# A change to a kernel

A Trainium2 kernel in raw Bass. Each change is traced through the code before it is run; then its result is given, and at the end why.

## The inputs

From the reference program:

~~~python
kernel_name = 'mk_gnn_preln_d2_gnn_r32_62fa8a'
~~~

The reference program's inputs, by name, type and shape:

~~~text
x: float32 [1250, 128]
src: int32 [20000]
dst: int32 [20000]
edge_attr_4: float32 [20000, 4]
L0_gnn_W: float32 [128, 128]
L0_gnn_b_W: float32 [128]
L0_gnn_a_src: float32 [128]
L0_gnn_a_dst: float32 [128]
L0_gnn_a_b: float32 [1]
L0_gnn_res_W: float32 [128, 128]
L0_gnn_res_b: float32 [128]
L0_gnn_Wi: float32 [384, 128]
L0_gnn_Wh_g: float32 [384, 128]
L0_gnn_bi: float32 [384]
L0_gnn_bh: float32 [384]
L1_gnn_W_edge: float32 [4, 128, 128]
L1_gnn_b_edge: float32 [4, 128]
L1_gnn_W_ih: float32 [384, 128]
L1_gnn_W_hh: float32 [384, 128]
L1_gnn_b_ih: float32 [384]
L1_gnn_b_hh: float32 [384]
~~~

## The kernel

This version passes the check below. Parts that the changes do not touch are left out, as marked.

~~~python
from contextlib import ExitStack
from collections import namedtuple
import numpy as np
import concourse.bass as bass
from concourse import mybir
ALU = mybir.AluOpType
ACT = mybir.ActivationFunctionType
AX = mybir.AxisListType
F32 = mybir.dt.float32
F16 = mybir.dt.float16
BF16 = mybir.dt.bfloat16
F8 = mybir.dt.float8e4
I32 = mybir.dt.int32
U16 = mybir.dt.uint16
P = 128
N = 1250
E = 20000
TYPES = 4
STEPS = 4
NT = -(-N // P)
NP = NT * P
LAST = N - (NT - 1) * P
ET = -(-E // P)
EFULL = E // P
EREST = E - EFULL * P
GROUP = 4
RING = 2 * GROUP
SLOW = 5
LANE_PART = 20
WIN = 64
SUB = WIN // 2
NW = NP // WIN
NS = NP // SUB
ETP = -(-ET // GROUP) * GROUP
assert ETP % LANE_PART == 0 and ETP % SLOW == 0
SLOTS = NW * ETP
CELLS = NT * WIN
HALF = CELLS // 2
CH = 256
NCH = NP // CH
BASE = 16
ROOM = 22627.0
UNIT = 512.0
LOW_NIBBLES = 0x0F0F
READY = 8
SLOPE = 0.2
CEIL = 1e30
EPS = 1e-5
FAR = 1e30
LOWEST = -1e20
PAD_DST = 1 << 13
W_GAT, W_RES, W_GI, W_GH, W_IH, W_HH, W_EDGE, NWT = 0, 1, 2, 5, 8, 11, 14, 18
B_W, A_SRC, A_DST, B_RES, B_GI, B_GH, B_IH, B_HH, B_EDGE, NB = 0, 1, 2, 3, 4, 7, 10, 13, 16, 20
def build(nc, x, src, dst, attr, W, b_W, a_src, a_dst, a_b, res_W, res_b, Wi, Wh_g, bi, bh,
          W_edge, b_edge, W_ih, W_hh, b_ih, b_hh, out):
    with ExitStack() as ctx:
        def sb(name, shape, dt):
            return ctx.enter_context(nc.sbuf_tensor(name, shape, dt))
        def ps(name, shape, dt=F32):
            return ctx.enter_context(nc.psum_tensor(name, shape, dt))
        def sem(name):
            return ctx.enter_context(nc.semaphore(name))
        def sems(tag, names):
            return namedtuple("Semaphores", names)(*(sem(tag + n) for n in names.split()))
        ident = sb("ident", [P, P], F32)
        diff = sb("diff", [P, P], F32)
        ones = sb("ones", [P, P], F32)
        iota = sb("iota", [P, CELLS], F16)
        lanes16 = sb("lanes16", [P, ETP], F16)
        iota_w = sb("iota_w", [P, NS], F32)
        base_w = sb("base_w", [P, NW], F32)
        row_up = sb("row_up", [P, 2], F32)
        row_down = sb("row_down", [P, 2], F32)
        zero16 = sb("zero16", [P, HALF], BF16)
        power = sb("power", [P, NT], F32)
        few = sb("few", [P, 1], F32)
        ident16 = sb("ident16", [P, P], F16)
        a_rows = sb("a_rows", [P, P], F32)
        far = sb("far", [P, 1], F32)
        store = sb("store", [P, ETP * P], BF16)
        used = [0]
        def carve(shape, dt, size):
            lo, n = used[0], size * int(np.prod(shape))
            used[0] += n
            assert used[0] <= 2 * ETP * P
            v = store[:, lo // 2:(lo + n) // 2]
            if dt != BF16:
                v = v.bitcast(dt)
            names = "abcd"[:len(shape)]
            return v.rearrange(f"p ({' '.join(names)}) -> p {' '.join(names)}",
                               **dict(zip(names[1:], shape[1:]))) if len(shape) > 1 else v
# ... lines 92 to 113 left out
        fields = sb("fields", [P, 3, ETP], F32)
        cell_w = sb("cell_w", [P, 2, ETP], F32)
        cell_hot = sb("cell_hot", [P, 6, CELLS], BF16)
        half_hot = cell_hot[:].rearrange("p u c -> p (u c)")[:, 0:RING * HALF].rearrange("p (u c) -> p u c", u=RING)
# ... lines 118 to 123 left out
        excess = sb("excess", [P, NT * P], BF16)
# ... lines 125 to 135 left out
        absent = sb("absent", [P, NT * P], F32)
# ... lines 137 to 198 left out
        psA, psB, psC, psD = (small[:, q] for q in range(4))
        smallf = small[:].rearrange("p b c -> p (b c)")
        bigf = big[:].rearrange("p b c -> p (b c)")
        L = sems("ld_", "attr src dst x w0 w1 w2 w3 w4 w5 w6 bias ab out")
        C = sems("c_", "iota pads const ident ident16 free lane_no")
        S0 = sems("s0_", "chain lane_rows lanes_T lanes16 rows ranks ranks_T best best_T table fields_T fields b_diag "
                  "w_T w_sb bias_sb hn stats var rstd norm lanes "
                  "h_T h_sb b_cols proj_ps proj folded Wh_ps Wh s_ps s_rows s_flat s_dst s_lift")
        E1 = sems("e_", "sq link bound scale bias wide w_T w_sb spread rows_ps rows")
        K = sems("k_", "cellw taken pair slot window evac digits countT absent counted excess rowmax logit "
                 "lmax shift bent exps probs probT probsb agg denom recip attn")
        G = sems("g_", "a_ps aS gates rz z uu vv n dd ee h turn")
        T = sems("t_", "ps full hi lo")
        X = sems("x_", "ps sum stats mv var rstd norm hn hT_ps hT")
        F = sems("f_", "ps out")
        V = sems("v_", "total total_ps verdict general")
        Z = sems("z_", "start weights cells slot pair window counts sums kept biased zero nodes nodes_sb taken")
        block = ctx.enter_context(nc.Block())
        def fwin(f):
            return f.rearrange("p (i d) -> p i d", i=NT)
        def there(n):
            return not isinstance(n, int) or 0 <= n < NT
        def later(n, k=1):
            return not isinstance(n, int) or n >= k
        def edge_tiles(eng, j, ahead):
            word = eng.value_load(table[0:1, j:j + 1], min_val=0, max_val=65536 * (ETP + 1))
            first, second, tiles = eng.snap(word & 255), eng.snap((word >> 8) & 255), eng.snap(word >> 16)
            return (first, second, tiles, ahead), eng.snap(ahead + 2 * tiles)
        def sub_tile(first, k):
            return nc.s_assert_within(first + k, 0, ETP - GROUP, skip_runtime_bounds_check_because=
                                      "first is a tile of edges, and the groups from it on end within ETP")
        def slow_tile(s, J, t):
            return NT + (s * NT + J) * TYPES + t
        def slow_edges(n, half, k, u):
            return (n * 2 + half) * ETP + k * SLOW + u
        def cell_banks(layer, k):
            pair = k % 2 if layer == 1 else (0, 0, 0, 1, 0)[k]
            return ((big[:, 2], big[:, 3]), (psB, psC))[pair]
        def width(layer, c):
            return min(CH, N - c * CH) if layer == 1 else CH
        def nodes_bank(c):
            return big[:, c, 0:CH] if c < 2 else psA[:, 0:CH]
# ... lines 241 to 269 left out
        def _(pool):
            g = nc.gpsimd
            g.memset(dst_r, PAD_DST).then_inc(C.pads, 1)
            g.memset(src_r[:, 1], 0).then_inc(C.pads, 1)
            g.memset(attr_r[:, 1], 0.0).then_inc(C.pads, 1)
            g.memset(xn[:, NT - 1], 0.0).then_inc(C.pads, 1)
            kw = dict(allow_small_or_imprecise_dtypes=True)
            g.iota(diff[:], pattern=[[1, P]], base=0, channel_multiplier=-1, **kw).then_inc(C.iota, 1)
            g.iota(iota_w[:], pattern=[[1, NS]], base=0, channel_multiplier=0, **kw).then_inc(C.iota, 1)
            g.iota(base_w[:], pattern=[[CELLS, NW]], base=0, channel_multiplier=0, **kw).then_inc(C.iota, 1)
            g.iota(row_up[:], pattern=[[P, 2]], base=1, channel_multiplier=1, **kw).then_inc(C.iota, 1)
            g.iota(row_down[:], pattern=[[-P, 2]], base=2 * P, channel_multiplier=-1, **kw).then_inc(C.iota, 1)
            g.iota(iota[:], pattern=[[1, CELLS]], base=0, channel_multiplier=0, **kw).then_inc(C.iota, 1)
            g.memset(zero16[:], 0.0).then_inc(C.const, 1)
            g.memset(power[:], -0.5).then_inc(C.const, 1)
            g.memset(few[:], 1.0 - BASE).then_inc(C.const, 1)
            g.memset(ones[:], 1.0).then_inc(C.const, 1)
            g.memset(Wh[:, :, P:P + 1], 1.0).then_inc(C.const, 1)
            def norm_scale():
                pool.wait_ge(S0.var, 1)
                g.tensor_tensor(rstd[:], var_e[:], power[:], ALU.pow).then_inc(S0.rstd, 1)
# ... lines 291 to 295 left out
            g.tensor_tensor(edge_b[:], be, be, ALU.mult)
            g.tensor_scalar(edge_sq[:], edge_sq[:], 256.0, None, ALU.mult).then_inc(E1.link, 1)
            pool.wait_ge(E1.link, 1)
            g.tensor_tensor(edge_sq[:], edge_sq[:], edge_b[:], ALU.add).then_inc(E1.link, 1)
# ... lines 300 to 303 left out
            pool.wait_ge(E1.link, 4)
            g.tensor_scalar(edge_q[:, 2:3], edge_q[:, 2:3], 1e-30, None, ALU.add).then_inc(E1.link, 1)
            pool.wait_ge(E1.link, 5)
            g.tensor_tensor(edge_q[:, 3:4], edge_q[:, 2:3], power[:, 0:1], ALU.pow).then_inc(E1.bound, 1)
            pool.wait_ge(E1.scale, 1)
            g.tensor_tensor(edge_b[:], be, edge_up[:, 0:1].to_broadcast([P, TYPES]), ALU.mult).then_inc(E1.bias, 1)
            def chunk_scale(y, c):
                i = slice(2 * c, 2 * c + 2)
                pool.wait_ge(X.var, y + 1)
                g.tensor_tensor(rstd[:, i], var_e[:, i], power[:, i], ALU.pow).then_inc(X.rstd, 1)
            def slow_cells(n, J):
                pool.wait_ge(Z.window, 2 * n + 1)
                for half in range(2):
                    last = g.tensor_tensor(cell_w[:, half], fields[:, 2],
                                           base_w[:, bass.ds(2 * J + half, 1)].to_broadcast([P, ETP]), ALU.subtract)
                last.then_inc(Z.cells, 1)
            for c in range(NCH):
                chunk_scale(c, c)
            pool.wait_ge(V.general, 1)
            flag = pool.value_load(general[0:1, 0:1], min_val=0, max_val=1)
            with pool.If(flag):
                with pool.Fori(0, NT) as J:
                    slow_cells(J, J)
                for c in range(NCH):
# ... lines 328 to 333 left out
        def _(act):
# ... lines 335 to 338 left out
            a.dma_start(brow[A_DST:A_DST + 1], a_dst.rearrange("(a d) -> a d", a=1)).then_inc(L.bias, 16)
            a.dma_start(brow[B_RES:B_RES + 1], res_b.rearrange("(a d) -> a d", a=1)).then_inc(L.bias, 16)
            for v, at in ((bi, B_GI), (bh, B_GH), (b_ih, B_IH), (b_hh, B_HH)):
                a.dma_start(brow[at:at + 3], v.rearrange("(a d) -> a d", d=P)).then_inc(L.bias, 16)
            a.dma_start(ab_col[:], a_b.rearrange("(a b) -> a b", a=1).to_broadcast([P, 1])).then_inc(L.ab, 16)
            a.dma_start(wn[:, W_RES], res_W).then_inc(L.w1, 16)
            a.dma_start(brow[B_EDGE:B_EDGE + TYPES], b_edge).then_inc(L.bias, 16)
            for v, at, s in ((Wi, W_GI, L.w2), (Wh_g, W_GH, L.w3)):
                a.dma_start(wn[:, at:at + 3], v.rearrange("(g o) d -> o g d", o=P)).then_inc(s, 16)
            act.wait_ge(C.iota, 6)
            a.copy(lane_no, iota[:, 0:P].unsqueeze(2).to_broadcast([P, P, LANE_PART])).then_inc(C.lane_no, 1)
            act.wait_ge(S0.lanes_T, 1)
            a.copy(lanes16[:], big[:, 3, 0:ETP]).then_inc(S0.lanes16, 1)
            a.copy(fields[:, 0], big[:, 3, 0:ETP])
            act.wait_ge(S0.fields_T, 1)
            a.copy(fields[:, 2], psD[:, 0:ETP]).then_inc(S0.fields, 1)
            a.copy(fields[:, 1], psC[:, 0:ETP]).then_inc(S0.fields, 1)
            def layernorm_relu(tiles):
                for i in tiles:
                    last = a.activation(hn[:, i], xn[:, i], ACT.Relu, bias=nmr[:, i:i + 1],
                                        scale=rstd[:, i:i + 1])
                return last
            def evac(J, half):
                act.wait_ge(K.window, 2 * J + half + 1)
                if J > 0:
                    act.wait_ge(K.digits, J)
                o = packed.rearrange("p (i d) -> p i d", i=NT)[:, :, half * WIN:(half + 1) * WIN]
                a.copy(o.rearrange("p i (b d) -> p b i d", b=2),
                       big[:, 2 * half:2 * half + 2, 0:HALF].rearrange("p b (i d) -> p b i d", d=SUB)
                       ).then_inc(K.evac, 1)
            def absences(n):
                act.wait_ge(K.countT, n + 1)
                if later(n):
                    act.wait_ge(K.exps, n)
                a.activation(absent[:], smallf[:, 0:NP], ACT.Relu, bias=far[:, 0:1], scale=-FAR).then_inc(K.absent, 1)
            def counts_out(n, total=None):
                if later(n):
                    act.wait_ge(K.probs, n)
                a.activation(count[:], smallf[:, 0:NP], ACT.Copy, accum_out=total).then_inc(K.counted, 1)
            def excesses(n):
                act.wait_ge(K.counted, n + 1)
                if n > 0:
                    act.wait_ge(K.excess, n)
                a.activation(excess[:], count[:], ACT.Relu, bias=few[:, 0:1],
                             accum_out=excess_sum[:, n:n + 1]).then_inc(K.excess, 1)
            def exponentials(n):
                act.wait_ge(K.bent, n + 1)
                act.wait_ge(K.shift, n + 1)
                if later(n):
                    act.wait_ge(K.probT, n)
                a.activation(exp_a[:], bent[:], ACT.Exp, bias=shift_col[:, 0:1]).then_inc(K.exps, 1)
            def probs_out(n):
                act.wait_ge(K.probT, n + 1)
                if later(n):
                    act.wait_ge(K.agg, n)
                a.copy(probT[:], smallf[:, 0:NP]).then_inc(K.probsb, 1)
            def attn_out(n, J):
                act.wait_ge(K.recip, n + 1)
                a.activation(attn[:, bass.ds(J, 1)].rearrange("p a d -> p (a d)"), psD[:, 0:P], ACT.Copy,
                             scale=denom_r[:, 0:1]).then_inc(K.attn, 1)
            def turn(J):
                if there(J - 1):
                    evac(J - 1, 1)
                if there(J - 3):
                    probs_out(J - 3)
                if there(J - 4):
                    attn_out(J - 4, J - 4)
                if there(J - 2):
                    exponentials(J - 2)
                if there(J):
                    evac(J, 0)
                if there(J - 1):
                    absences(J - 1)
                    counts_out(J - 1, count_sum[:, J - 1:J])
                    excesses(J - 1)
# ... lines 414 to 468 left out
            def attention_in(g, c):
                act.wait_ge(G.a_ps, g + 1)
                if g >= 2:
                    act.wait_ge(G.gates, g - 1)
                a.activation(aS[:, g % 2], big[:, c % 2, 0:CH], ACT.Identity,
                             bias=bcol[:, B_RES:B_RES + 1]).then_inc(G.aS, 1)
            def cell_gates(layer, g, q, k, w, first=False):
                bank_rz, bank_n = cell_banks(layer, k)
                act.wait_ge(G.gates, g + 1)
                if not first:
                    act.wait_ge(G.ee, g - 1)
                a.activation(rz[:, q, 0, 0:w], bank_rz[:, 0:w], ACT.Tanh, bias=gb[:, layer, 0:1], scale=0.5)
                a.activation(hnb[:, q, 0:w], bank_n[:, CH:CH + w], ACT.Identity, bias=gb[:, layer, 3:4],
                             scale=0.5).then_inc(G.rz, 1)
                a.activation(rz[:, q, 1, 0:w], bank_rz[:, CH:CH + w], ACT.Tanh, bias=gb[:, layer, 1:2],
                             scale=0.5).then_inc(G.z, 1)
            def cell_new(g, q, w, first=False):
                act.wait_ge(G.vv, g + 1)
                if not first:
                    act.wait_ge(G.h, g - 1)
                a.activation(nn[:, q, 0:w], vv[:, q, 0:w], ACT.Tanh).then_inc(G.n, 1)
            def first_gates(c):
                cell_gates(0, c, c % 2, c, CH, c < 2)
            def first_new(c):
                cell_new(c, c % 2, CH, c < 2)
            def second_norm(y, c):
                act.wait_ge(X.norm, y + 1)
                for i in (2 * c, 2 * c + 1):
                    last = a.activation(hn[:, i], x1[:, i], ACT.Relu, bias=nmr[:, i:i + 1], scale=rstd[:, i:i + 1])
                last.then_inc(X.hn, 1)
            def second_h(y, c):
                act.wait_ge(X.hT_ps, y + 1)
                a.copy(h1[:, c * CH:(c + 1) * CH], big[:, c % 2, 0:CH]).then_inc(X.hT, 1)
            def split_hi(s, i):
                act.wait_ge(T.full, NT * s + i + 1)
                a.copy(m16[s % 2][:, i, 0], full[:, i % 2]).then_inc(T.hi, 1)
# ... lines 505 to 552 left out
            def slow_counts(n):
                act.wait_ge(Z.window, 2 * n + 3)
                o = count32.rearrange("p (i d) -> p i d", i=NT)
                for half in range(2):
                    last = a.copy(o[:, :, half * WIN:(half + 1) * WIN].rearrange("p i (b d) -> p b i d", b=2),
                                  big[:, 2 * half:2 * half + 2, 0:HALF].rearrange("p b (i d) -> p b i d", d=SUB))
                last.then_inc(Z.counts, 1)
            def step(s):
                for c in range(NCH):
                    g = NCH * (s + 1) + c
                    cell_gates(1, g, g % 2, g, width(1, c))
                    cell_new(g, g % 2, width(1, c))
                    if s < STEPS - 1:
                        for i in ((), (0, 1), (2, 3, 4, 5), (6, 7), (8, 9))[c]:
                            split_hi(s + 1, i)
            def slow_step(s, parity):
                with act.Fori(0, NT) as J:
                    with act.Fori(0, TYPES) as t:
# ... lines 571 to 573 left out
                        o = sums.rearrange("p t n -> p (t n)")
                        a.copy(o[:, bass.ds(t * NP + J * P, P)], psB[:, 0:P]).then_inc(Z.kept, 1)
                for c in range(NCH):
                    q = (parity + c) % 2
# ... lines 578 to 603 left out
                    step(s)
        @block.vector
        def _(dve):
            v = nc.vector
            n = [0]
            def link(ins):
                n[0] += 1
                ins.then_inc(S0.chain, 1)
                dve.wait_ge(S0.chain, n[0])
            dve.wait_ge(C.iota, 6)
            v.tensor_scalar(ident[:], diff[:], 0.0, None, ALU.is_equal).then_inc(C.ident, 1)
            v.tensor_scalar(ident16[:], diff[:], 0.0, UNIT, ALU.is_equal, ALU.mult).then_inc(C.ident16, 1)
            v.memset(far[:], FAR).then_inc(C.free, 1)
            dve.wait_ge(L.dst, 48)
            v.tensor_scalar(tmp_i[:, 0], dst_r, 5, None, ALU.logical_shift_right)
            link(v.tensor_scalar(tmp_i[:, 1], dst_r, SUB - 1, None, ALU.bitwise_and))
            link(v.tensor_copy(win_r, tmp_i[:, 0]))
            v.tensor_reduce(win_lo[:], win_r, AX.X, ALU.min)
            link(v.tensor_reduce(win_hi[:], win_r, AX.X, ALU.max))
# ... lines 623 to 653 left out
            for i in range(NT):
                last = v.bn_aggr(mv[:, i], stats[:, i])
            last.then_inc(S0.stats, 1)
            def edge_scales():
                dve.wait_ge(E1.bound, 1)
                up, down = edge_up[:].bitcast(I32), edge_down[:, 0:1].bitcast(I32)
                link(v.tensor_scalar(edge_up[:], edge_q[:, 3:4], ROOM, None, ALU.mult))
                link(v.tensor_scalar(up, up, 23, 23, ALU.logical_shift_right, ALU.logical_shift_left))
                v.tensor_scalar(down, up, -1.0, float(263 << 23), ALU.mult, ALU.add).then_inc(E1.scale, 1)
            def window_cells(j, half):
                if j >= 2:
                    dve.wait_ge(K.pair, ends[j - 2])
                v.tensor_scalar(cell_w[:, half], fields[:, 2], -float(CELLS * j), None, ALU.add).then_inc(K.cellw, 1)
            dve.wait_ge(S0.stats, 1)
            v.tensor_scalar(var_e[:], mv[:, :, 1], EPS, None, ALU.add).then_inc(S0.var, 1)
            dve.wait_ge(S0.best_T, 1)
            dve.wait_ge(C.const, 5)
            up, down = (psB[0:1, q * NS:(q + 1) * NS].rearrange("p (w b) -> p w b", b=2) for q in range(2))
            begin, tiles_of, room = rg_f[:, 0], rg_n[:, 0], rg_n[:, 1]
            link(v.tensor_scalar(rg_f[:, 1], down, -1.0, 2.0 * P, ALU.mult, ALU.add))
            link(v.tensor_tensor(begin, rg_f[:, 1], up, ALU.min))
            link(v.tensor_tensor(rg_f[:, 1], up, begin, ALU.subtract))
            link(v.tensor_tensor(rg_n[:, 2], rg_f[:, 1, :, 0], rg_f[:, 1, :, 1], ALU.max))
            link(v.tensor_scalar(rg_i[:, 0], rg_n[:, 2], GROUP - 1.0, None, ALU.add))
            link(v.tensor_scalar(rg_i[:, 1], rg_i[:, 0], 2, None, ALU.logical_shift_right))
            link(v.tensor_scalar(tiles_of, rg_i[:, 1], 1.0, float(GROUP), ALU.max, ALU.mult))
            link(v.tensor_scalar(room, tiles_of, -1.0, float(ETP), ALU.mult, ALU.add))
            link(v.tensor_tensor(begin, begin, room.unsqueeze(2).to_broadcast([1, NW, 2]), ALU.min))
            link(v.scalar_tensor_tensor(rg_n[:, 2], begin[:, :, 1], 256.0, begin[:, :, 0], ALU.mult, ALU.add))
            v.scalar_tensor_tensor(table[:], tiles_of, 65536.0, rg_n[:, 2], ALU.mult, ALU.add).then_inc(S0.table, 1)
            dve.wait_ge(S0.fields, 2)
            window_cells(0, 0)
            window_cells(1, 1)
            dve.wait_ge(S0.rstd, 1)
            v.scalar_tensor_tensor(nmr[:], mv[:, :, 0], -1.0, rstd[:], ALU.mult, ALU.mult).then_inc(S0.norm, 1)
            dve.wait_ge(S0.lanes16, 1)
            dve.wait_ge(C.lane_no, 1)
            for k in range(0, ETP, LANE_PART):
                last = v.tensor_tensor(lane_hot[:, :, k:k + LANE_PART],
                                       lanes16[:, k:k + LANE_PART].unsqueeze(1).to_broadcast([P, P, LANE_PART]),
                                       lane_no[:], ALU.is_equal)
            last.then_inc(S0.lanes, 1)
            def gate_biases():
                dve.wait_ge(S0.bias_sb, 1)
                for l, (gi, gh) in enumerate(((B_GI, B_GH), (B_IH, B_HH))):
                    link(v.tensor_tensor(gb[:, l, 0:2], bcol[:, gi:gi + 2], bcol[:, gh:gh + 2], ALU.add))
                    v.tensor_scalar(gb[:, l, 0:2], gb[:, l, 0:2], 0.5, None, ALU.mult)
                    v.tensor_copy(gb[:, l, 2:3], bcol[:, gi + 2:gi + 3])
                    link(v.tensor_scalar(gb[:, l, 3:4], bcol[:, gh + 2:gh + 3], 0.5, None, ALU.mult))
            def one_hots(j, half, tiles_of):
                first, second, tiles, ahead = tiles_of
                dve.wait_ge(K.cellw, j + 1)
                dve.sem_inc(K.taken, 1)
                with dve.Fori(0, tiles, GROUP) as k:
                    before = dve.snap(ahead + 2 * k)
                    for b, begin in enumerate((first, second)):
                        tile = sub_tile(begin, k)
                        for u in range(0, GROUP, 2):
                            dve.wait_ge(K.slot, before + b * GROUP + u + 2)
                            for q in (u, u + 1):
                                last = v.tensor_scalar(half_hot[:, b * GROUP + q], iota[:, b * HALF:(b + 1) * HALF],
                                                       cell_w[:, half, bass.ds(tile + q, 1)],
                                                       fields[:, 1, bass.ds(tile + q, 1)],
                                                       ALU.is_equal, ALU.mult)
                            last.then_inc(K.pair, 2)
            def read_digits(n):
                dve.wait_ge(K.evac, 2 * n + 2)
                pk = packed.rearrange("p (i d) -> p i d", i=NT)
                v.tensor_scalar(nibbles[:, 0, :, n * P:(n + 1) * P], pk, LOW_NIBBLES, None, ALU.bitwise_and)
                v.tensor_scalar(nibbles[:, 1, :, n * P:(n + 1) * P], pk, 4, LOW_NIBBLES,
                                ALU.logical_shift_right, ALU.bitwise_and).then_inc(K.digits, 1)
            def row_max(n, J):
                dve.wait_ge(K.absent, n + 1)
                if not isinstance(n, int):
                    dve.sem_inc(Z.taken, 1)
                v.tensor_tensor_reduce(masked[:], s_rows[:], absent[:], 1.0, LOWEST, ALU.subtract, ALU.max,
                                       top_col[:, 0:1]).then_inc(K.rowmax, 1)
                dve.wait_ge(K.rowmax, n + 1)
                sd = s_dst[:, bass.ds(J, 1)]
                v.scalar_tensor_tensor(bent[:], masked[:], s_lift[:, bass.ds(J, 1)], s_flat[:], ALU.add,
                                       ALU.max).then_inc(K.bent, 1)
                v.scalar_tensor_tensor(logit_col[:], top_col[:], s_low[:, 0:1], sd, ALU.max, ALU.add).then_inc(K.logit, 1)
                dve.wait_ge(K.logit, n + 1)
                v.scalar_tensor_tensor(lmax_col[:], logit_col[:], SLOPE, logit_col[:], ALU.mult,
                                       ALU.max).then_inc(K.lmax, 1)
                dve.wait_ge(K.lmax, n + 1)
                if later(n):
                    dve.wait_ge(K.exps, n)
                v.scalar_tensor_tensor(shift_col[:], sd, SLOPE, lmax_col[:], ALU.mult,
                                       ALU.subtract).then_inc(K.shift, 1)
            def weigh(n):
                dve.wait_ge(K.exps, n + 1)
                dve.wait_ge(K.counted, n + 1)
                v.scalar_tensor_tensor(exp_a[:], exp_a[:], CEIL, count[:], ALU.min, ALU.mult).then_inc(K.probs, 1)
            def reciprocals(n):
                dve.wait_ge(K.agg, n + 1)
                v.tensor_scalar(denom[:], psD[:, P:P + 1], 1e-30, None, ALU.max).then_inc(K.denom, 1)
                dve.wait_ge(K.denom, n + 1)
                if later(n):
                    dve.wait_ge(K.attn, n)
                v.reciprocal(denom_r[:], denom[:]).then_inc(K.recip, 1)
            def next_range(j):
                if j < NW:
                    ranges[j], ends[j] = edge_tiles(dve, j, ends[j - 1])
            def turn(J):
                if there(J):
                    one_hots(2 * J, 0, ranges[2 * J])
                if there(J - 1):
                    read_digits(J - 1)
                if there(J + 1):
                    window_cells(2 * J + 2, 0)
                if there(J - 2):
                    weigh(J - 2)
                next_range(2 * J + 1)
                next_range(2 * J + 2)
                if there(J):
                    one_hots(2 * J + 1, 1, ranges[2 * J + 1])
                if there(J - 1):
                    row_max(J - 1, J - 1)
                if there(J + 1):
                    window_cells(2 * J + 3, 1)
                if there(J - 3):
                    reciprocals(J - 3)
            dve.wait_ge(S0.table, 1)
            ranges, ends = {}, {-1: 0}
            next_range(0)
            for J in range(NT):
                turn(J)
                if J == 0:
                    gate_biases()
                    dve.wait_ge(S0.s_dst, 1)
                    v.tensor_scalar(s_lift[:], s_dst[:], 1.0 - SLOPE, None, ALU.mult).then_inc(S0.s_lift, 1)
                    dve.wait_ge(S0.s_flat, 1)
                    v.tensor_reduce(s_low[:], s_rows[:], AX.X, ALU.min).then_inc(S0.s_lift, 1)
                    dve.wait_ge(S0.s_lift, 2)
                if J == 1:
                    edge_scales()
            def totals():
                dve.wait_ge(K.counted, NT)
                dve.wait_ge(K.excess, NT)
                v.tensor_reduce(total[:, 0:1], count_sum[:], AX.X, ALU.add)
                v.tensor_reduce(total[:, 1:2], excess_sum[:], AX.X, ALU.add).then_inc(V.total, 1)
            def verdicts():
                dve.wait_ge(V.total_ps, 1)
                v.tensor_scalar(verdict[:, 0:1], psA[0:1, 0:1], float(E), None, ALU.not_equal)
                v.tensor_scalar(verdict[:, 1:2], psA[0:1, 1:2], 0.0, None, ALU.is_gt).then_inc(V.verdict, 1)
                dve.wait_ge(V.verdict, 1)
                v.tensor_tensor(general[:], verdict[:, 0:1], verdict[:, 1:2], ALU.max).then_inc(V.general, 1)
            def cell_front(layer, g, q, k, w, first=False):
                dve.wait_ge(G.rz, g + 1)
                if later(g):
                    dve.wait_ge(G.vv, g)
                v.scalar_tensor_tensor(uu[:, 0:w], rz[:, q, 0, 0:w], 1.0, hnb[:, q, 0:w], ALU.add,
                                       ALU.mult).then_inc(G.uu, 1)
                dve.wait_ge(G.uu, g + 1)
                if not first:
                    dve.wait_ge(G.n, g - 1)
                v.scalar_tensor_tensor(vv[:, q, 0:w], cell_banks(layer, k)[1][:, 0:w], gb[:, layer, 2:3], uu[:, 0:w],
                                       ALU.add, ALU.add).then_inc(G.vv, 1)
            def cell_back(layer, c, g, q, w):
                h = (hT, h1)[layer]
                cs = slice(c * CH, c * CH + w)
                dve.wait_ge(G.n, g + 1)
                v.tensor_tensor(dd[:, 0:w], h[:, cs], nn[:, q, 0:w], ALU.subtract).then_inc(G.dd, 1)
                dve.wait_ge(G.dd, g + 1)
                dve.wait_ge(G.z, g + 1)
                v.scalar_tensor_tensor(ee[:, 0:w], rz[:, q, 1, 0:w], 1.0, dd[:, 0:w], ALU.add,
                                       ALU.mult).then_inc(G.ee, 1)
                dve.wait_ge(G.ee, g + 1)
                v.scalar_tensor_tensor(h1[:, cs], ee[:, 0:w], 0.5, nn[:, q, 0:w], ALU.mult,
                                       ALU.add).then_inc(G.h, 1)
            def first_front(c):
                cell_front(0, c, c % 2, c, CH, c < 2)
            def first_back(c):
                cell_back(0, c, c, c % 2, CH)
            def layer_sum(y, c):
                i = slice(2 * c, 2 * c + 2)
                dve.wait_ge(X.ps, y + 1)
                v.tensor_tensor(x1[:, i], xn[:, i], nodes_bank(c).rearrange("p (i d) -> p i d", d=P),
                                ALU.add).then_inc(X.sum, 1)
                dve.wait_ge(X.sum, y + 1)
                for i in (2 * c, 2 * c + 1):
                    last = v.bn_stats(stats[:, i], x1[:, i])
                last.then_inc(X.stats, 1)
            def variances(y, c):
                dve.wait_ge(X.stats, y + 1)
                for i in (2 * c, 2 * c + 1):
                    last = v.bn_aggr(mv[:, i], stats[:, i])
                last.then_inc(X.mv, 1)
                dve.wait_ge(X.mv, y + 1)
                i = slice(2 * c, 2 * c + 2)
                v.tensor_scalar(var_e[:, i], mv[:, i, 1], EPS, None, ALU.add).then_inc(X.var, 1)
            def second_norm(y, c):
                i = slice(2 * c, 2 * c + 2)
                dve.wait_ge(X.rstd, y + 1)
                v.scalar_tensor_tensor(nmr[:, i], mv[:, i, 0], -1.0, rstd[:, i], ALU.mult, ALU.mult).then_inc(X.norm, 1)
            def features_in(s, i):
                n = NT * s + i
                dve.wait_ge(T.ps, n + 1)
                if n >= 2:
                    dve.wait_ge(T.lo, n - 1)
                v.tensor_tensor(full[:, i % 2], big[:, i % 2], edge_rows[:], ALU.add).then_inc(T.full, 1)
            def split_lo(s, i):
                dve.wait_ge(T.hi, NT * s + i + 1)
                v.tensor_tensor(m16[s % 2][:, i, 1], full[:, i % 2], m16[s % 2][:, i, 0],
                                ALU.subtract).then_inc(T.lo, 1)
# ... lines 860 to 926 left out
            def outputs(c):
                dve.wait_ge(F.ps, c + 1)
                v.tensor_tensor(xn[:, 2 * c:2 * c + 2], x1[:, 2 * c:2 * c + 2],
                                big[:, c % 2, 0:CH].rearrange("p (i d) -> p i d", d=P), ALU.add).then_inc(F.out, 1)
            def messages_in(c, g):
                w = width(1, c)
                dve.wait_ge(G.a_ps, g + 1)
                dve.wait_ge(G.gates, g - 1)
                v.tensor_scalar(aS[:, g % 2, 0:w], (psA, psD)[g % 2][:, 0:w], edge_down[:, 0:1], None,
                                ALU.mult).then_inc(G.aS, 1)
            def step(s):
                g = NCH * (s + 1)
                def front(c):
                    cell_front(1, g + c, (g + c) % 2, g + c, width(1, c))
                def back(c):
                    cell_back(1, c, g + c, (g + c) % 2, width(1, c))
                def features(*tiles):
                    if s < STEPS - 1:
                        for i in tiles:
                            features_in(s + 1, i)
                def splits(*tiles):
                    if s < STEPS - 1:
                        for i in tiles:
                            split_lo(s + 1, i)
                def out_chunk(c):
                    if s == STEPS - 1:
                        outputs(c)
# ... lines 954 to 983 left out
            def slow_messages_in(c, g, q):
                dve.wait_ge(G.a_ps, g + 1)
                dve.wait_ge(G.gates, g - 1)
                v.scalar_tensor_tensor(aS[:, q], psA[:, 0:CH], edge_down[:, 1:2], biasT[:, c * CH:(c + 1) * CH],
                                       ALU.mult, ALU.add).then_inc(G.aS, 1)
# ... lines 989 to 1038 left out
        def _(pe):
# ... lines 1040 to 1059 left out
            def spans():
                for lo in range(0, NP, 512):
                    yield lo, min(NP, lo + 512)
# ... lines 1063 to 1079 left out
            pe.wait_ge(S0.table, 1)
            pe.wait_ge(S0.fields, 2)
            pe.wait_ge(S0.proj, 1)
            pe.wait_ge(S0.hn, 1)
# ... lines 1084 to 1094 left out
            def score_rows():
                pe.wait_ge(S0.Wh, 1)
                pe.wait_ge(S0.s_dst, 1)
                for lo, hi in spans():
                    last = mm(smallf[:, lo:hi], a_rows[:], hT[:, lo:hi], start=True, stop=True)
                last.then_inc(S0.s_ps, 1)
            def window(j, half, tiles_of):
                if later(j, 2):
                    pe.wait_ge(K.evac, j - 1)
                for b in range(2):
                    mm(big[:, 2 * half + b, 0:2], zero16[:, 0:P], zero16[:, 0:2], start=True, stop=False,
                       skip_group_check=True)
                first, second, tiles, ahead = tiles_of
                with pe.Fori(0, tiles, GROUP) as k:
                    before = pe.snap(ahead + 2 * k)
                    for b, begin in enumerate((first, second)):
                        tile = sub_tile(begin, k)
                        for u in range(0, GROUP, 2):
                            pe.wait_ge(K.pair, before + b * GROUP + u + 2)
                            for q in (u, u + 1):
                                last = mm(big[:, 2 * half + b, 0:HALF],
                                          lane_hot[:, :, bass.ds(tile + q, 1)].rearrange("p l a -> p (l a)"),
                                          half_hot[:, b * GROUP + q], start=False, stop=False, skip_group_check=True)
                            last.then_inc(K.slot, 2)
                for b in range(2):
                    last = mm(big[:, 2 * half + b, 0:2], zero16[:, 0:P], zero16[:, 0:2], start=False, stop=True,
                              skip_group_check=True)
                last.then_inc(K.window, 1)
            def count_turn(n):
                pe.wait_ge(K.digits, n + 1)
                if n >= 2:
                    pe.wait_ge(K.probsb, n - 1)
                else:
                    pe.wait_ge(S0.s_rows, 1)
                for i in range(NT):
                    for q in range(TYPES):
                        last = mm(smallf[:, i * P:(i + 1) * P], A8[:, q // 2, i, n * P:(n + 1) * P, q % 2], ident16[:],
                                  start=(q == 0), stop=(q == TYPES - 1), skip_group_check=True)
                last.then_inc(K.countT, 1)
            def prob_turn(n, counted):
                pe.wait_ge(K.probs, n + 1)
                pe.wait_ge(K.absent, counted)
                pe.wait_ge(K.counted, counted)
                for i in range(NT):
                    last = t_.transpose(smallf[:, i * P:(i + 1) * P], exp_a[:, i * P:(i + 1) * P], ident[:])
                last.then_inc(K.probT, 1)
            def aggregate(n):
                pe.wait_ge(K.probsb, n + 1)
                if later(n):
                    pe.wait_ge(K.attn, n)
                for i in range(NT):
                    last = mm(psD[:, 0:P + 1], probT[:, i * P:(i + 1) * P], Wh[:, i], start=(i == 0),
                              stop=(i == NT - 1), skip_group_check=True)
                last.then_inc(K.agg, 1)
            def edge_weights():
                pe.wait_ge(E1.wide, 1)
                for t in range(TYPES):
                    last = t_.transpose(psD[:, t * P:(t + 1) * P], wn[:, W_EDGE + t], ident[:])
                last.then_inc(E1.w_T, 1)
            def edge_biases():
                pe.wait_ge(E1.w_sb, 1)
                pe.wait_ge(E1.spread, 1)
                mm(psD, ones[:], spread.rearrange("p t o -> p (t o)"), start=True, stop=True).then_inc(E1.rows_ps, 1)
            ahead = [0]
            def next_window(j, half):
                tiles_of, ahead[0] = edge_tiles(pe, j, ahead[0])
                window(j, half, tiles_of)
            def turn(J):
                if there(J):
                    next_window(2 * J, 0)
                if J == 0:
                    score_rows()
                if there(J - 1):
                    count_turn(J - 1)
                if there(J - 3):
                    aggregate(J - 3)
                if there(J):
                    next_window(2 * J + 1, 1)
                if there(J - 2):
                    prob_turn(J - 2, min(J, NT))
# ... lines 1175 to 1185 left out
            def gates_h(layer, g, c, k):
                h = (hT, h1)[layer][:, c * CH:c * CH + width(layer, c)]
                wh, w = (W_GH, W_HH)[layer], width(layer, c)
                bank_rz, bank_n = cell_banks(layer, k)
                mm(bank_n[:, CH:CH + w], wT[:, wh + 2], h, start=True, stop=True, skip_group_check=True)
                mm(bank_rz[:, 0:w], wT[:, wh], h, start=True, stop=False, skip_group_check=True)
                mm(bank_rz[:, CH:CH + w], wT[:, wh + 1], h, start=False, stop=False, skip_group_check=True)
            def gates_x(layer, g, c, k, q):
                wx, w = (W_GI, W_IH)[layer], width(layer, c)
                bank_rz, bank_n = cell_banks(layer, k)
                a = aS[:, q, 0:w]
                pe.wait_ge(G.aS, g + 1)
                mm(bank_rz[:, 0:w], wT[:, wx], a, start=False, stop=True, skip_group_check=True)
                mm(bank_n[:, 0:w], wT[:, wx + 2], a, start=True, stop=True, skip_group_check=True)
                mm(bank_rz[:, CH:CH + w], wT[:, wx + 1], a, start=False, stop=True,
                   skip_group_check=True).then_inc(G.gates, 1)
            def cell_free(g):
                pe.wait_ge(G.vv, g + 1)
                pe.wait_ge(G.z, g + 1)
            def residual(c, attended):
                pe.wait_ge(K.attn, attended)
                mm(big[:, c % 2, 0:CH], wT[:, W_RES], hT[:, c * CH:(c + 1) * CH], start=True, stop=False,
                   skip_group_check=True)
                for i in range(2):
                    last = mm(big[:, c % 2, i * P:(i + 1) * P], attn[:, 2 * c + i], ident[:], start=False, stop=(i == 1),
                              skip_group_check=True)
                last.then_inc(G.a_ps, 1)
            def nodes_turn(g, c):
                pe.wait_ge(G.h, g + 1)
                for i in range(2):
                    last = t_.transpose(nodes_bank(c)[:, i * P:(i + 1) * P],
                                        h1[:, c * CH + i * P:c * CH + (i + 1) * P], ident[:])
                last.then_inc(X.ps, 1)
            def hidden_turn(y, c):
                pe.wait_ge(X.hn, y + 1)
                for i in range(2):
                    last = t_.transpose(big[:, c % 2, i * P:(i + 1) * P], hn[:, 2 * c + i], ident[:])
                last.then_inc(X.hT_ps, 1)
            def features(s, i):
                if s == 0:
                    pe.wait_ge(X.hT, i // 2 + 1)
                else:
                    pe.wait_ge(G.h, NCH * s + i // 2 + 1)
                    pe.wait_ge(T.full, NT * s + i - 1)
                mm(big[:, i % 2], h1[:, i * P:(i + 1) * P], wT[:, W_EDGE:NWT].rearrange("p t o -> p (t o)"),
                   start=True, stop=True).then_inc(T.ps, 1)
# ... lines 1232 to 1331 left out
            def slow_count_turn(n, J):
                pe.wait_ge(Z.counts, J + 2)
                pe.wait_ge(K.probsb, n)
                for i in range(NT):
                    last = t_.transpose(smallf[:, i * P:(i + 1) * P], count32[:, i * P:(i + 1) * P], ident[:])
                last.then_inc(K.countT, 1)
            def out_turn(c, g):
                pe.wait_ge(G.h, g + 1)
                for i in range(2):
                    last = t_.transpose(big[:, c % 2, i * P:(i + 1) * P],
                                        h1[:, c * CH + i * P:c * CH + (i + 1) * P], ident[:])
                last.then_inc(F.ps, 1)
# ... lines 1344 to 1346 left out
                def next_features(*tiles):
                    if more:
                        for i in tiles:
                            features(s + 1, i)
                def cells_h(c):
                    cell_free(g + c - 2)
                    gates_h(1, g + c, c, g + c)
                def cells_x(c):
                    gates_x(1, g + c, c, g + c, (g + c) % 2)
                def out_chunk(c):
                    if not more:
                        if c >= 2:
                            pe.wait_ge(F.out, c - 1)
                        out_turn(c, g + c)
# ... lines 1361 to 1467 left out
INPUTS = ["x", "src", "dst", "edge_attr_4", "L0_gnn_W", "L0_gnn_b_W", "L0_gnn_a_src", "L0_gnn_a_dst",
# ... lines 1469 to 1471 left out
def kernel(**inputs):
# ... lines 1473 to 1477 left out
    for name in INPUTS:
        a = np.ascontiguousarray(inputs[name])
        arrays["in_" + name] = a
        args.append(nc.dram_tensor("in_" + name, a.shape, mybir.dt.from_np(a.dtype), kind="ExternalInput").ap())
    o = nc.dram_tensor("out_0", (N, P), F32, kind="ExternalOutput").ap()
# ... lines 1483 to 1485 left out
~~~

## The check

Each version is built for the chip and then run in the instruction-level simulator with its race detector on. The run must end, and the outputs must be finite and agree with the reference within bounds. A version can fail by a data race, a semaphore race, a deadlock, NaN or inf, wrong values, a read of memory that it has not written, or a refusal by the build. The simulator fills memory that was never written with NaN and refuses most reads of bytes that still belong to an earlier tile. The race detector takes semaphore waits and drains, with what follows from them, as order. Queue order serves between TensorE's matmuls and transposes, except in the row-tile case below; on another engine it does not order a compute instruction's write after an earlier compute instruction's read, whatever the distance. It also counts as data races, when nothing orders them, two engines on one PSUM bank and 32-partition quadrant, reads included; two matmuls from different row tiles of one tiling mode into one bank and quadrant; and two Pool instructions in which different Q7 cores both read or both write the same 16 partitions, the cores being counted from each operand's start partition. A wait on an engine's compute instruction covers its earlier compute instructions. Most reads of SBUF or PSUM bytes last written under another tensor's name are refused, padding included.

## Change 1, to the kernel above

~~~diff
--- before.py
+++ after.py
@@ -68,7 +68,8 @@
         iota = sb("iota", [P, CELLS], F16)
         lanes16 = sb("lanes16", [P, ETP], F16)
         iota_w = sb("iota_w", [P, NS], F32)
-        base_w = sb("base_w", [P, NW], F32)
+        base_w = sb("base_w", [P, 2, NW], F32)
+        part = sb("part", [P, 2, 2, GROUP], F32)
         row_up = sb("row_up", [P, 2], F32)
         row_down = sb("row_down", [P, 2], F32)
         zero16 = sb("zero16", [P, HALF], BF16)
@@ -205,7 +206,7 @@
                   "w_T w_sb bias_sb hn stats var rstd norm lanes "
                   "h_T h_sb b_cols proj_ps proj folded Wh_ps Wh s_ps s_rows s_flat s_dst s_lift")
         E1 = sems("e_", "sq link bound scale bias wide w_T w_sb spread rows_ps rows")
-        K = sems("k_", "cellw taken pair slot window evac digits countT absent counted excess rowmax logit "
+        K = sems("k_", "parts taken pair slot window evac digits countT absent counted excess rowmax logit "
                  "lmax shift bent exps probs probT probsb agg denom recip attn")
         G = sems("g_", "a_ps aS gates rz z uu vv n dd ee h turn")
         T = sems("t_", "ps full hi lo")
@@ -276,7 +277,8 @@
             kw = dict(allow_small_or_imprecise_dtypes=True)
             g.iota(diff[:], pattern=[[1, P]], base=0, channel_multiplier=-1, **kw).then_inc(C.iota, 1)
             g.iota(iota_w[:], pattern=[[1, NS]], base=0, channel_multiplier=0, **kw).then_inc(C.iota, 1)
-            g.iota(base_w[:], pattern=[[CELLS, NW]], base=0, channel_multiplier=0, **kw).then_inc(C.iota, 1)
+            g.memset(base_w[:, 0], 0.0).then_inc(C.iota, 1)
+            g.iota(base_w[:, 1], pattern=[[CELLS, NW]], base=0, channel_multiplier=0, **kw).then_inc(C.iota, 1)
             g.iota(row_up[:], pattern=[[P, 2]], base=1, channel_multiplier=1, **kw).then_inc(C.iota, 1)
             g.iota(row_down[:], pattern=[[-P, 2]], base=2 * P, channel_multiplier=-1, **kw).then_inc(C.iota, 1)
             g.iota(iota[:], pattern=[[1, CELLS]], base=0, channel_multiplier=0, **kw).then_inc(C.iota, 1)
@@ -315,7 +317,7 @@
                 pool.wait_ge(Z.window, 2 * n + 1)
                 for half in range(2):
                     last = g.tensor_tensor(cell_w[:, half], fields[:, 2],
-                                           base_w[:, bass.ds(2 * J + half, 1)].to_broadcast([P, ETP]), ALU.subtract)
+                                           base_w[:, 1, bass.ds(2 * J + half, 1)].to_broadcast([P, ETP]), ALU.subtract)
                 last.then_inc(Z.cells, 1)
             for c in range(NCH):
                 chunk_scale(c, c)
@@ -345,7 +347,7 @@
             a.dma_start(brow[B_EDGE:B_EDGE + TYPES], b_edge).then_inc(L.bias, 16)
             for v, at, s in ((Wi, W_GI, L.w2), (Wh_g, W_GH, L.w3)):
                 a.dma_start(wn[:, at:at + 3], v.rearrange("(g o) d -> o g d", o=P)).then_inc(s, 16)
-            act.wait_ge(C.iota, 6)
+            act.wait_ge(C.iota, 7)
             a.copy(lane_no, iota[:, 0:P].unsqueeze(2).to_broadcast([P, P, LANE_PART])).then_inc(C.lane_no, 1)
             act.wait_ge(S0.lanes_T, 1)
             a.copy(lanes16[:], big[:, 3, 0:ETP]).then_inc(S0.lanes16, 1)
@@ -610,7 +612,7 @@
                 n[0] += 1
                 ins.then_inc(S0.chain, 1)
                 dve.wait_ge(S0.chain, n[0])
-            dve.wait_ge(C.iota, 6)
+            dve.wait_ge(C.iota, 7)
             v.tensor_scalar(ident[:], diff[:], 0.0, None, ALU.is_equal).then_inc(C.ident, 1)
             v.tensor_scalar(ident16[:], diff[:], 0.0, UNIT, ALU.is_equal, ALU.mult).then_inc(C.ident16, 1)
             v.memset(far[:], FAR).then_inc(C.free, 1)
@@ -660,10 +662,6 @@
                 link(v.tensor_scalar(edge_up[:], edge_q[:, 3:4], ROOM, None, ALU.mult))
                 link(v.tensor_scalar(up, up, 23, 23, ALU.logical_shift_right, ALU.logical_shift_left))
                 v.tensor_scalar(down, up, -1.0, float(263 << 23), ALU.mult, ALU.add).then_inc(E1.scale, 1)
-            def window_cells(j, half):
-                if j >= 2:
-                    dve.wait_ge(K.pair, ends[j - 2])
-                v.tensor_scalar(cell_w[:, half], fields[:, 2], -float(CELLS * j), None, ALU.add).then_inc(K.cellw, 1)
             dve.wait_ge(S0.stats, 1)
             v.tensor_scalar(var_e[:], mv[:, :, 1], EPS, None, ALU.add).then_inc(S0.var, 1)
             dve.wait_ge(S0.best_T, 1)
@@ -682,8 +680,6 @@
             link(v.scalar_tensor_tensor(rg_n[:, 2], begin[:, :, 1], 256.0, begin[:, :, 0], ALU.mult, ALU.add))
             v.scalar_tensor_tensor(table[:], tiles_of, 65536.0, rg_n[:, 2], ALU.mult, ALU.add).then_inc(S0.table, 1)
             dve.wait_ge(S0.fields, 2)
-            window_cells(0, 0)
-            window_cells(1, 1)
             dve.wait_ge(S0.rstd, 1)
             v.scalar_tensor_tensor(nmr[:], mv[:, :, 0], -1.0, rstd[:], ALU.mult, ALU.mult).then_inc(S0.norm, 1)
             dve.wait_ge(S0.lanes16, 1)
@@ -702,20 +698,23 @@
                     link(v.tensor_scalar(gb[:, l, 3:4], bcol[:, gh + 2:gh + 3], 0.5, None, ALU.mult))
             def one_hots(j, half, tiles_of):
                 first, second, tiles, ahead = tiles_of
-                dve.wait_ge(K.cellw, j + 1)
                 dve.sem_inc(K.taken, 1)
+                base = base_w[:, :, j:j + 1].to_broadcast([P, 2, GROUP])
                 with dve.Fori(0, tiles, GROUP) as k:
-                    before = dve.snap(ahead + 2 * k)
+                    done = [dve.snap(ahead + 2 * k + (b + 1) * GROUP) for b in range(2)]
                     for b, begin in enumerate((first, second)):
-                        tile = sub_tile(begin, k)
-                        for u in range(0, GROUP, 2):
-                            dve.wait_ge(K.slot, before + b * GROUP + u + 2)
-                            for q in (u, u + 1):
-                                last = v.tensor_scalar(half_hot[:, b * GROUP + q], iota[:, b * HALF:(b + 1) * HALF],
-                                                       cell_w[:, half, bass.ds(tile + q, 1)],
-                                                       fields[:, 1, bass.ds(tile + q, 1)],
-                                                       ALU.is_equal, ALU.mult)
-                            last.then_inc(K.pair, 2)
+                        dve.wait_ge(K.pair, done[b])
+                        v.tensor_tensor(part[:, b], fields[:, 1:3, bass.ds(sub_tile(begin, k), GROUP)], base,
+                                        ALU.subtract).then_inc(K.parts, GROUP)
+                    for b in range(2):
+                        dve.wait_ge(K.parts, done[b])
+                        dve.wait_ge(K.slot, done[b])
+                        for u in range(GROUP):
+                            last = v.tensor_scalar(half_hot[:, b * GROUP + u], iota[:, b * HALF:(b + 1) * HALF],
+                                                   part[:, b, 1, u:u + 1], part[:, b, 0, u:u + 1],
+                                                   ALU.is_equal, ALU.mult)
+                            if u % 2:
+                                last.then_inc(K.pair, 2)
             def read_digits(n):
                 dve.wait_ge(K.evac, 2 * n + 2)
                 pk = packed.rearrange("p (i d) -> p i d", i=NT)
@@ -760,8 +759,6 @@
                     one_hots(2 * J, 0, ranges[2 * J])
                 if there(J - 1):
                     read_digits(J - 1)
-                if there(J + 1):
-                    window_cells(2 * J + 2, 0)
                 if there(J - 2):
                     weigh(J - 2)
                 next_range(2 * J + 1)
@@ -770,12 +767,11 @@
                     one_hots(2 * J + 1, 1, ranges[2 * J + 1])
                 if there(J - 1):
                     row_max(J - 1, J - 1)
-                if there(J + 1):
-                    window_cells(2 * J + 3, 1)
                 if there(J - 3):
                     reciprocals(J - 3)
             dve.wait_ge(S0.table, 1)
             ranges, ends = {}, {-1: 0}
+            dve.sem_inc(K.pair, RING)
             next_range(0)
             for J in range(NT):
                 turn(J)
@@ -1110,7 +1106,7 @@
                     for b, begin in enumerate((first, second)):
                         tile = sub_tile(begin, k)
                         for u in range(0, GROUP, 2):
-                            pe.wait_ge(K.pair, before + b * GROUP + u + 2)
+                            pe.wait_ge(K.pair, before + RING + b * GROUP + u + 2)
                             for q in (u, u + 1):
                                 last = mm(big[:, 2 * half + b, 0:HALF],
                                           lane_hot[:, :, bass.ds(tile + q, 1)].rearrange("p l a -> p (l a)"),
~~~

### Trace

1. The hunks, in order.
- `base_w` grows to `[P, 2, NW]`; new `part` `[P, 2, 2, GROUP]` F32.
- `K.cellw` is renamed `K.parts`.
- Pool: `memset(base_w[:, 0], 0.0)` is added and the iota goes to `base_w[:, 1]`; `C.iota` now totals 7.
- `slow_cells` reads `base_w[:, 1, ds]`.
- ACT waits for `C.iota` 7.
- DVE waits for `C.iota` 7.
- `window_cells` is removed, with its waits on `K.pair` and its two first calls.
- `one_hots` is rewritten: writes `part`, waits on `K.pair`, `K.parts`, `K.slot` at `done[b]`.
- The `window_cells` calls in DVE `turn` are removed.
- `dve.sem_inc(K.pair, RING)` is added.
- PE `window` waits on `K.pair` with `+ RING`.

2. Constants. NT=10, NP=1280, ET=157, ETP=160, NW=20, CELLS=640, HALF=320, GROUP=4, RING=8. Growth of SBUF per partition: 80 bytes for `base_w`, 64 for `part`.

3. `C.iota`. Pool increments: `diff`, `iota_w`, memset, `base_w[:, 1]`, `row_up`, `row_down`, `iota`, which makes 7. Both printed waits are at 7, so the DVE read of `base` comes after both halves are written. The memset and the iota write disjoint columns (0..19 and 20..39) and both start at partition 0, so the same Q7 core serves the same partitions and the Pool rule is not met. A PE or SP wait on `C.iota` in left-out lines cannot be checked.

4. Values. Old scalars: `fields[:, 2] - CELLS*j` and `fields[:, 1]`. New: `part[:, b] = fields[:, 1:3, tile:tile+4] - base`, with `base[:, 0] = 0` and `base[:, 1] = 640*j`. So `part[:, b, 0]` is `fields[:, 1]` and `part[:, b, 1]` is the cell. The call passes `part[:, b, 1, u]` to `is_equal` and `part[:, b, 0, u]` to `mult`, the old order. The largest base, 640·19=12160, is exact in fp32. Shapes: out `[P,2,4]`, in0 `[P,2,4]`, base `[P,2,1]` broadcast to `[P,2,4]`. All operands start at partition 0 in SBUF, and both pointer scalars are F32. `sub_tile` bounds the start to 156, so the slice ends at 160=ETP.

5. Source of `K.slot`. The old first wait was `K.slot >= 2` before PE had run anything, so a left-out line must lift `K.slot` by RING at the start; the printed lines do not show it. With that lift, old wait `before + b*4 + u + 2` means PE has finished slots up to `b*4+u+1` of the previous trip. The new wait `done[b] = before + (b+1)*4` equals the largest old value for that b (u=2). It asks only for the previous trip's matmuls.

6. First trip, j=0, k=0, `ahead`=0, `done`=[4, 8]. `K.pair` is 8 after the `sem_inc`, so both `K.pair` waits pass. The two `tensor_tensor` take `K.parts` to 4, then 8. b=0: `K.parts>=4` and `K.slot>=4` pass, four one-hots, `K.pair` 10, 12. b=1: `K.parts>=8`, `K.slot>=8`, `K.pair` 14, 16. PE waits `0+8+b*4+u+2` = 10, 12, 14, 16, matching each increment. PE takes `K.slot` to 10, 12, 14, 16.

7. Second trip, k=4, before=8, `done`=[12, 16]. Question: can the write to `part[:, 0]` overtake the first trip's scalar reads of it? `dve.wait_ge(K.pair, 12)` is met by the increment on u=3 of b=0, which covers all four readers. `part[:, 1]` waits for 16, the last one-hot of b=1. `K.parts` reaches 12, 16, equal to `done`. `half_hot` slots 0..3 are rewritten after `K.slot>=12`, the PE increment after slot 3. PE waits 18, 20, 22, 24, which DVE supplies. No cycle: DVE needs only PE's previous trip, PE needs only DVE's present one.

8. Across windows and the last trip. `edge_tiles` returns `ahead + 2*tiles`, and each trip adds 8 to each of the three semaphores for 4 of k. `tiles` is a multiple of 4, so `before` runs on in steps of 8. For window 0 with tiles=8, window 1 starts at before=16, `done`=[20, 24], while `K.pair` holds 24 and `K.parts` climbs from 16 to 20, 24. The last trip of window 19 follows the same pattern, with `base_w[:, :, 19:20]` in bounds.

9. Can different increments meet a `K.pair` wait? The semaphore now has a sequencer increment, `sem_inc(K.pair, 8)`, and engine increments of 2. The Trainium skill's PSUM page warns that a sequencer increment signals dispatch, not completion. Here it stands before any one-hot is dispatched on the same queue and certifies no data: waits at 4 and 8 guard a `part` nobody has read. PE's lowest wait, 10, needs both the 8 and the first engine increment. All later increments come from DVE alone, whose queue the same page gives as strict FIFO. `K.parts` has one producer; a wait at 4 is met by the b=0 write.

10. Waits that leave with `window_cells`. `K.pair >= ends[j-2]` guarded `cell_w`, which the fast path no longer touches. `K.cellw` ordered the scalar read after the write; `K.parts` does that now. `fields[:, 1:3]` is still covered by `dve.wait_ge(S0.fields, 2)`, which remains. `slow_cells` writes all of `cell_w[:, half]` on Pool before `Z.cells`, so the slow path does not need the removed writes for printed reads; slow_hots and slow_window are left out, and any use of `K.pair` or `K.cellw` there is not visible.

11. `dve.sem_inc(K.taken, 1)` formerly came after the `K.cellw` wait. No printed line waits on `K.taken`; its count per call is unchanged at one, and its consumer, if any, is not shown.

12. Neighbours and registers. The two `tensor_tensor` write disjoint halves of `part`. The one-hots follow a semaphore wait, which meets the same-engine read-after-write warning on the VectorE page. Inside the loop there are two snapped `done` values instead of one `before`, while dynamic slices fall from sixteen to two per trip. `dve.snap` in a comprehension runs at trace time inside the `Fori` body. A strided middle dimension with a register offset on `fields` steps 160 elements within the partition row of 480, so it stays in the tensor.

13. Weighing. No printed line shows a fault. The riskiest new access is the rewrite of `part[:, b]` against the previous trip's pointer-scalar reads, closed by `dve.wait_ge(K.pair, done[b])` with the RING lift; the read side is closed by `dve.wait_ge(K.parts, done[b])`. Remaining risks, all only possible: a semaphore complaint over the mixed increments on `K.pair`, a left-out wait on `C.iota` or `K.pair` not adjusted, or a register limit at build. The forecast is a pass.

Verdict before the run: it passes the check (chance of passing: 80 in 100).

### Result

The version passed the check. It also gave the right result on a Trainium2 chip.

## Why change 1 passed

A near version failed with a data race:

~~~text
RaceCondition: Single-core race (core 0)
WRITE(part) without proper synchronization with prior op READ(part) which is DVE instruction #72, but this WRITE is only synchronized with DVE instructions through #71.
Prior Instruction I-1359 : DVE TensorScalarPtr wait:S[k_slot]>=R[DVE_tmp_1355] out=[dt.bfloat16@cell_hot_set:[[3840, 128], [1, 320]]] in=[dt.float16@iota_set:[[640, 128], [1, 320]], dt.float32@part_set+4:[[16, 128], [1, 1]], dt.float32@part_set:[[16, 128], [1, 1]]] op0=AluOpType.is_equal reverse0=False op1=AluOpType.mult reverse1=False apply_transpose=False is_tensor_scalar_addr=False is_scalar_tensor_tensor=False is_tensor_tensor_scan=False negate_second_output=False 
[cut]
~~~

From that version to this one:

~~~diff
--- before.py
+++ after.py
@@ -704,4 +704,5 @@
                     done = [dve.snap(ahead + 2 * k + (b + 1) * GROUP) for b in range(2)]
                     for b, begin in enumerate((first, second)):
+                        dve.wait_ge(K.pair, done[b])
                         v.tensor_tensor(part[:, b], fields[:, 1:3, bass.ds(sub_tile(begin, k), GROUP)], base,
                                         ALU.subtract).then_inc(K.parts, GROUP)
@@ -771,4 +772,5 @@
             dve.wait_ge(S0.table, 1)
             ranges, ends = {}, {-1: 0}
+            dve.sem_inc(K.pair, RING)
             next_range(0)
             for J in range(NT):
@@ -1105,5 +1107,5 @@
                         tile = sub_tile(begin, k)
                         for u in range(0, GROUP, 2):
-                            pe.wait_ge(K.pair, before + b * GROUP + u + 2)
+                            pe.wait_ge(K.pair, before + RING + b * GROUP + u + 2)
                             for q in (u, u + 1):
                                 last = mm(big[:, 2 * half + b, 0:HALF],
~~~

The new tile `part` is written on every trip and read as pointer scalars by one-hots on the same engine. The weak place is the next trip's `v.tensor_tensor(part[:, b], ...)` against the previous trip's reads. The deciding rule comes from the check's statement: outside TensorE, queue order does not order a compute instruction's write after an earlier compute instruction's read, whatever the distance.

The near version had no wait there. Its message names the pair: "WRITE(part)" against "READ(part)" by I-1359, a DVE TensorScalarPtr with scalars `part_set+4` and `part_set`. These are `part[:, 0, 1, 0]` and `part[:, 0, 0, 0]`, the one-hot for b=0, u=0. The write was synchronized only through #71, and the reader is #72.

`dve.wait_ge(K.pair, done[b])` closes this. `dve.sem_inc(K.pair, RING)` lifts the count by 8, so the first trip's waits at 4 and 8 pass. The first trip's one-hots then give 10, 12, 14, 16. The second trip waits for 12 and 16, the increments on u=3 of each b, which cover the earlier readers. The PE wait gains `+ RING` so that 10, 12, 14, 16 still mean finished pairs. The old `window_cells` guarded `cell_w` the same way, with `dve.wait_ge(K.pair, ends[j - 2])`. Whether the near version would go wrong on a chip: not run.

The trace in hindsight. The forecast was right. Step 7 decided it: the rewrite of `part[:, b]` waits for `K.pair` at 12 and 16, the exact access that raced in the near version. Steps 6 and 9 justified the lift of 8. Step 5 inferred the starting lift of `K.slot` from left-out lines; steps 3, 10 and 11 left unseen users of `C.iota`, `K.pair`, `K.cellw` and `K.taken` open. The pass settles step 13's doubts for the paths that ran: no semaphore race from the mixed increments, no register refusal at build. Whether the slow path under `pool.If(flag)` ran is not shown.

To carry over. When a change adds a small SBUF tile that VectorE rewrites on each loop trip and reads itself as pointer scalars, check that the rewrite waits on a semaphore raised by the previous trip's last reader or by a later compute instruction of VectorE, or comes after an explicit drain, or is otherwise ordered after that reader by semaphore waits and drains, with what follows from them. If that semaphore is lifted to let the first trip through, check that every other wait on it is shifted by the same amount.
